# A change to a kernel

A Trainium2 kernel in Tile for eight cores. Each change is traced through the code before it is run; then its result is given, and at the end why.

## The inputs

From the reference program:

~~~python
kernel_name = 'mk_adaln_d1_jaxref_r8_784c1a'
~~~

The reference program's inputs, by name, type and shape, before any split over the cores:

~~~text
L0_attn_x: bfloat16 [4, 512, 128]
L0_attn_Wq: bfloat16 [128, 128]
L0_attn_Wk: bfloat16 [128, 128]
L0_attn_Wv: bfloat16 [128, 128]
L0_attn_Wg: bfloat16 [128, 128]
L0_attn_Wo: bfloat16 [128, 128]
L0_attn_gn_w: bfloat16 [128]
L0_attn_gn_b: bfloat16 [128]
L0_ffn_W1: bfloat16 [8, 128, 256]
L0_ffn_b1: bfloat16 [8, 256]
L0_ffn_W3: bfloat16 [8, 128, 256]
L0_ffn_b3: bfloat16 [8, 256]
L0_ffn_W2: bfloat16 [8, 256, 128]
L0_ffn_b2: bfloat16 [8, 128]
L0_ffn_Wg: bfloat16 [128, 8]
L0_ffn_bg: bfloat16 [8]
L0_ffn_Wf: bfloat16 [128, 128]
L0_ffn_bf: bfloat16 [128]
L0_c: bfloat16 [4, 128]
L0_wmod: bfloat16 [128, 768]
~~~

## The kernel

This version passes the check below.

~~~python
import numpy as np
import ml_dtypes
from concourse import bass, mybir
from concourse.libnrt import PhysicalAddress, get_dma_mask_from_physical, logical_to_physical_core_id
F32 = mybir.dt.float32
BF16 = mybir.dt.bfloat16
ALU = mybir.AluOpType
ACTF = mybir.ActivationFunctionType
PSUM = bass.MemoryType.PSUM
_BD = ("core_a", "core_b")
def input_shard_spec():
    return {
        "L0_attn_x": (_BD, None, None),
        "L0_c": (_BD, None),
    }
def _tables():
    bf = ml_dtypes.bfloat16
    P = np.arange(128)
    head = P // 8
    d = P % 8
    ident = np.eye(128)
    perm = np.zeros((128, 128))
    for h in range(16):
        for i in range(4):
            perm[h * 8 + i + 4, h * 8 + i] = -1.0
            perm[h * 8 + i, h * 8 + i + 4] = 1.0
    same = (head[:, None] == head[None, :]).astype(np.float64)
    b8 = same / 8.0
    cent = ident - b8
    mean = np.full((128, 128), 1.0 / 128.0)
    causal = (P[:, None] % 32 <= np.arange(32)[None, :]).astype(np.float64)
    smask = (((P % 32) // 8)[:, None] == np.arange(4)[None, :]).astype(np.float64)
    con1 = np.concatenate([ident, perm, cent], axis=1)
    con2 = np.concatenate(
        [np.repeat(smask, 32, axis=1), ident - mean, mean, b8] + [causal] * 8 + [same, same], axis=1
    )
    inv = 1.0 / 10000.0 ** (np.arange(0, 8, 2) / 8.0)
    f = inv[d % 4]
    gam = 1.0 - 2.0 ** (-5.0 - head)
    lg = np.log(gam)
    def tab(t, sign, scale):
        ang = t[None, :] * f[:, None]
        w = np.exp(sign * t[None, :] * lg[:, None]) * scale
        return np.stack([np.cos(ang) * w, np.sin(ang) * w], axis=1)
    t = np.arange(256, dtype=np.float64)
    q = tab(t, 1.0, 8 ** -0.5)
    k = tab(t, -1.0, 1.0)
    rope = np.stack([k, q], axis=1).reshape(128, 1024)
    dyn = np.zeros((2, 128, 768))
    dyn[0, :, 0:128] = ident
    dyn[1, :, 128:256] = ident
    pk = tab(t - 256.0, -1.0, 1.0)
    dyn[1, :, 256:] = pk.transpose(2, 1, 0).reshape(128, 512)
    return con1.astype(bf), con2.astype(bf), rope.astype(bf), dyn.reshape(256, 768).astype(bf)
def kernel(tc, ins, outs):
    nc = tc.nc
    con1_np, con2_np, rope_np, dyn_np = _tables()
    con1_d = nc.inline_tensor(con1_np, name="kcon1")
    con2_d = nc.inline_tensor(con2_np, name="kcon2")
    rope_d = nc.inline_tensor(rope_np, name="krope")
    dyn_d = nc.inline_tensor(dyn_np, name="kdyn")
    with tc.tile_pool(name="wp", bufs=1) as wp, tc.tile_pool(name="pp", bufs=1, space=PSUM) as pp:
        def sb(shape, dt, name, tag=None, bufs=None):
            if tag is None:
                return wp.tile(shape, dt, name=name)
            return wp.tile(shape, dt, name=name, tag=tag, bufs=bufs)
        def bank(i, name, shape=(128, 512)):
            return pp.tile(list(shape), F32, name=name, tag="bank%d" % i)
        V, S, G, T = nc.vector, nc.scalar, nc.gpsimd, nc.tensor
        mm = T.matmul
        with tc.manual_schedule():
            x = sb([128, 2, 2, 128], BF16, "x")
            cT = sb([128, 1], BF16, "cT")
            con1 = sb([128, 384], BF16, "con1")
            wmod = sb([128, 768], BF16, "wmod")
            wk = sb([128, 128], BF16, "wk")
            wq = sb([128, 128], BF16, "wq")
            dyn = sb([128, 768], BF16, "dyn")
            rope = sb([128, 2, 2, 256], BF16, "rope")
            wv = sb([128, 128], BF16, "wv")
            wg = sb([128, 128], BF16, "wg")
            con2 = sb([128, 1024], BF16, "con2")
            ld = nc.sync.dma_start
            ld(out=x[:], in_=ins["L0_attn_x"][0].rearrange("(k p j) d -> p k j d", k=2, j=2))
            ld(out=cT[:], in_=ins["L0_c"].rearrange("o d -> d o"))
            ld(out=con1[:], in_=con1_d[:, :])
            ld(out=wv[:], in_=ins["L0_attn_Wv"][:, :])
            ld(out=rope[:].rearrange("p a b c -> p (a b c)"), in_=rope_d[:, :])
            ld(out=con2[:], in_=con2_d[:, :])
            half = S.partition_id() % 2
            S.dma_start(out=dyn[:], in_=dyn_d[bass.ds(half * 128, 128), :])
            S.preload_act_table_set("natural_log_exp_and_others")
            G.dma_start(out=wmod[:], in_=ins["L0_wmod"][:, :])
            G.dma_start(out=wk[:], in_=ins["L0_attn_Wk"][:, :])
            G.dma_start(out=wg[:], in_=ins["L0_attn_Wg"][:, :])
            G.dma_start(out=wq[:], in_=ins["L0_attn_Wq"][:, :])
            ident, perm, cent = con1[:, 0:128], con1[:, 128:256], con1[:, 256:384]
            sel = [dyn[:, 0:128], dyn[:, 128:256]]
            smask = con2[:, 0:128].rearrange("p (s j) -> p s j", s=4)
            cen2, mean2, b8 = con2[:, 128:256], con2[:, 256:384], con2[:, 384:512]
            emask = con2[:, 512:1024]
            same = con2[:, 768:896]
            wo = sb([128, 128], BF16, "wo")
            gnw = sb([128, 1], BF16, "gnw")
            gnb = sb([128, 1], BF16, "gnb")
            fg = sb([128, 8], BF16, "fg")
            b1 = sb([128, 8, 2], BF16, "b1")
            b3 = sb([8, 256], BF16, "b3")
            bgz = sb([128, 8], BF16, "bgz")
            bf = sb([1, 128], BF16, "bf")
            bfz = sb([128, 128], BF16, "bfz")
            b2 = sb([8, 128], BF16, "b2")
            w1 = sb([128, 8, 256], BF16, "w1")
            w3 = sb([128, 8, 256], BF16, "w3")
            w2 = sb([128, 8, 2, 128], BF16, "w2")
            wf = sb([128, 128], BF16, "wf")
            epsc = sb([128, 1], F32, "epsc")
            onec = sb([128, 1], F32, "onec")
            ones = sb([128, 256], BF16, "ones")
            vblk = sb([128, 8, 4, 4, 8], BF16, "vblk")
            V.memset(ones[:], 1.0)
            V.memset(epsc[:], 1e-5)
            V.memset(onec[:], 1.0)
            V.memset(bgz[:], 0.0)
            V.memset(bfz[:], 0.0)
            V.memset(vblk[:], 0.0)
            near = sb([128, 3, 256], BF16, "near")
            far = sb([128, 4, 256], BF16, "far")
            V.memset(near[:], 0.0)
            V.memset(far[:], 0.0)
            b3z = sb([128, 256], BF16, "b3z")
            b1z = sb([128, 256], BF16, "b1z")
            b1r = sb([2, 256], BF16, "b1r")
            G.memset(b1z[:], 0.0)
            sbz = sb([128, 15], BF16, "sbz")
            G.memset(b3z[:], 0.0)
            G.memset(sbz[:], 0.0)
            ld(out=wo[:], in_=ins["L0_attn_Wo"][:, :])
            ld(out=gnb[:], in_=ins["L0_attn_gn_b"].rearrange("(d o) -> d o", o=1))
            ld(out=gnw[:], in_=ins["L0_attn_gn_w"].rearrange("(d o) -> d o", o=1))
            ld(out=wf[:], in_=ins["L0_ffn_Wf"][:, :])
            ld(out=w3[:], in_=ins["L0_ffn_W3"].rearrange("e d h -> d e h"))
            ld(out=w1[:], in_=ins["L0_ffn_W1"].rearrange("e d h -> d e h"))
            ld(out=b3[:], in_=ins["L0_ffn_b3"][:, :])
            ld(out=b1r[:], in_=ins["L0_ffn_b1"][0:2, :])
            ld(out=b1[:], in_=ins["L0_ffn_b1"].rearrange("e (p b) -> p e b", b=2))
            ld(out=fg[:], in_=ins["L0_ffn_Wg"][:, :])
            ld(out=bgz[0:1, :], in_=ins["L0_ffn_bg"].rearrange("(o e) -> o e", o=1))
            ld(out=bf[:], in_=ins["L0_ffn_bf"].rearrange("(o d) -> o d", o=1))
            ld(out=w2[:], in_=ins["L0_ffn_W2"].rearrange("e (p b) o -> p e b o", b=2))
            ld(out=b2[:], in_=ins["L0_ffn_b2"][:, :])
            dum = [bank(2, "dum")]
            def keep_warm(n):
                for _ in range(n):
                    mm(dum[0][:, 0:256], ones[:, 0:128], ones[:], start=True, stop=True, skip_group_check=True)
            keep_warm(14)
            cc = sb([128, 1], F32, "cc")
            ce = sb([128, 3], F32, "ce")
            scf = sb([128, 1], F32, "scf")
            sc = sb([128, 2], BF16, "sc")
            st = sb([128, 4, 6], F32, "st")
            mv = sb([128, 4, 2], F32, "mv")
            x4 = x[:].rearrange("p k j d -> p (k j) d")
            V.tensor_scalar(cc[:], cT[:], -80.0, None, ALU.max)
            S.activation(ce[:, 0:1], cc[:], ACTF.Exp, scale=-1.0)
            lnv = sb([128, 4], F32, "lnv")
            rs = sb([128, 4], F32, "rs")
            def rstd(k):
                S.activation(lnv[:, k::2], mv[:, k::2, 1], ACTF.Ln, bias=epsc[:])
                return lambda: S.activation(rs[:, k::2], lnv[:, k::2], ACTF.Exp, scale=-0.5)
            xn = sb([128, 2, 2, 128], BF16, "xn")
            xn4 = xn[:].rearrange("p k j d -> p (k j) d")
            def norm(t):
                V.tensor_scalar(
                    xn4[:, t, :], x4[:, t, :], mv[:, t, 0:1], rs[:, t:t + 1], ALU.subtract, ALU.mult
                )
            V.bn_stats(st[:, 0, :], x4[:, 0, :])
            V.bn_stats(st[:, 2, :], x4[:, 2, :])
            V.bn_aggr(mv[:, 0, :], st[:, 0, :])
            V.bn_aggr(mv[:, 2, :], st[:, 2, :])
            S.activation(ce[:, 1:2], ce[:, 0:1], ACTF.Ln, bias=onec[:])
            exp02 = rstd(0)
            S.activation(ce[:, 2:3], ce[:, 1:2], ACTF.Exp, scale=-1.0)
            exp02()
            V.bn_stats(st[:, 1, :], x4[:, 1, :])
            V.bn_stats(st[:, 3, :], x4[:, 3, :])
            V.bn_aggr(mv[:, 1, :], st[:, 1, :])
            V.bn_aggr(mv[:, 3, :], st[:, 3, :])
            exp13 = rstd(1)
            exp13()
            V.tensor_tensor(sc[:, 0:1], cc[:], ce[:, 2:3], ALU.mult)
            V.tensor_tensor(scf[:], cc[:], ce[:, 2:3], ALU.mult)
            norm(0)
            norm(2)
            V.tensor_tensor(sc[:, 1:2], scf[:], sc[:, 0:1], ALU.subtract)
            norm(1)
            norm(3)
            pw1 = bank(1, "pw1")
            mm(pw1[:, 0:256], wk[:], con1[:, 0:256], start=True, stop=True)
            keep_warm(2)
            kqT = sb([128, 2, 2, 128], BF16, "kqT")
            pmod = bank(0, "pmod")
            for i, j in enumerate((0, 1, 3, 4)):
                mm(pmod[:, i:i + 1], wmod[:, j * 128:(j + 1) * 128], sc[:, 0:1], start=True, stop=(j not in (1, 4)))
                if j in (1, 4):
                    mm(pmod[:, i:i + 1], ident, ones[:, 0:1], start=False, stop=True)
            mod = sb([128, 4], F32, "mod")
            S.copy(mod[:], pmod[:, 0:4])
            pw2 = bank(7, "pw2")
            keep_warm(2)
            vgT = sb([128, 2, 128], BF16, "vgT")
            S.copy(kqT[:, 0].rearrange("p r d -> p (r d)"), pw1[:, 0:256])
            gabs = sb([128, 129], F32, "gabs")
            gsgn = sb([128, 129], F32, "gsgn")
            gr = sb([128, 129], F32, "gr")
            pxt = [bank(3, "pxt0"), bank(5, "pxt1")]
            pxp = bank(6, "pxp")
            hm = sb([128, 256], BF16, "hm")
            hp = sb([128, 2, 128], BF16, "hp")
            for j in range(2):
                for k in range(2):
                    mm(pxt[j][:, 0:128], xn[:, k, j, :], sel[k], start=(k == 0), stop=(k == 1))
            for j in range(2):
                mm(pxp[:, 128 * j:128 + 128 * j], xn[:, 0, j, :], ident, start=True, stop=True)
            pmg = bank(4, "pmg")
            for k in range(2):
                mm(pmg[:, 0:1], wmod[:, 256:384], sc[:, k:k + 1], start=(k == 0), stop=(k == 1))
            for k in range(2):
                mm(
                    pmg[:, 1:129], sc[:, k:k + 1].to_broadcast([128, 128]), wmod[:, 640:768],
                    start=(k == 0), stop=(k == 1),
                )
            pw1q = bank(1, "pw1q")
            mm(pw1q[:, 0:256], wq[:], con1[:, 0:256], start=True, stop=True)
            mm(pw2[:, 0:128], wv[:], cent, start=True, stop=True)
            mm(pw2[:, 128:256], wg[:], ident, start=True, stop=True)
            S.activation(hm[:, 0::2], pxt[0][:, 0:128], ACTF.Identity, bias=mod[:, 0:1], scale=mod[:, 1:2])
            V.tensor_scalar(hm[:, 1::2], pxt[1][:, 0:128], mod[:, 1:2], mod[:, 0:1], ALU.mult, ALU.add)
            S.activation(gabs[:], pmg[:, 0:129], ACTF.Abs, scale=2.0)
            S.copy(kqT[:, 1].rearrange("p r d -> p (r d)"), pw1q[:, 0:256])
            S.copy(vgT[:].rearrange("p a d -> p (a d)"), pw2[:, 0:256])
            S.activation(
                hp[:].rearrange("p j k -> p (j k)"), pxp[:, 0:256], ACTF.Identity,
                bias=mod[:, 0:1], scale=mod[:, 1:2],
            )
            V.tensor_scalar(gsgn[:], pmg[:, 0:129], 0.0, 0.5, ALU.is_ge, ALU.subtract)
            V.scalar_tensor_tensor(gr[:], gabs[:], 0.5, gsgn[:], ALU.max, ALU.mult)
            keep_warm(2)
            G.tensor_copy(sbz[:, 7:8], mod[:, 2:3])
            xc = sb([128, 4, 128], BF16, "xc")
            for t in range(4):
                G.tensor_scalar(xc[:, t, :], x4[:, t, :], mv[:, t, 0:1], None, ALU.subtract)
            wog = sb([128, 128], BF16, "wog")
            G.tensor_scalar(wog[:], wo[:], gr[:, 0:1], None, ALU.mult)
            pk = bank(4, "pk")
            pq = bank(5, "pq")
            pgt = bank(3, "pgt")
            gcl = sb([128, 256], F32, "gcl")
            for r in range(2):
                mm(pk[:, r * 256:r * 256 + 256], kqT[:, 0, r, :], hm[:], start=True, stop=True)
            for r in range(2):
                mm(pq[:, r * 256:r * 256 + 256], kqT[:, 1, r, :], hm[:], start=True, stop=True)
            pvr = bank(1, "pvr")
            mm(pgt[:, 0:256], vgT[:, 1, :], hm[:], start=True, stop=True)
            graw = sb([128, 256], F32, "graw")
            S.copy(graw[:], pgt[:, 0:256])
            wvs = vgT[:, 0, :].rearrange("p (g s e) -> p g s e", g=4, s=4)
            for c in range(8):
                for s in range(4):
                    mm(
                        pvr[32 * s:32 * s + 32, 32 * c:32 * c + 32], hm[:, 32 * c:32 * c + 32], wvs[:, :, s, :],
                        start=True, stop=True,
                    )
            pkp = bank(6, "pkp")
            for j in range(2):
                mm(
                    pkp[:, j * 256:j * 256 + 256], hp[:, j, :], kqT[:, 0].rearrange("p r d -> p (r d)"),
                    start=True, stop=True,
                )
            pv = bank(7, "pv")
            for j in range(2):
                mm(pv[:, 256 + j * 128:384 + j * 128], hp[:, j, :], vgT[:, 0, :], start=True, stop=True)
            for t in range(2):
                mm(pv[:, t * 128:t * 128 + 128], hm[:, t * 128:t * 128 + 128], vgT[:, 0, :], start=True, stop=True)
            keep_warm(3)
            km = sb([128, 2, 256], BF16, "km")
            kr = sb([128, 256], BF16, "kr")
            kz = sb([128, 8, 4, 32], BF16, "kz")
            qm = sb([128, 2, 256], BF16, "qm")
            qr = sb([128, 256], BF16, "qr")
            V.tensor_tensor(km[:].rearrange("p a b -> p (a b)"), pk[:], rope[:, 0].rearrange("p a b -> p (a b)"), ALU.mult)
            V.tensor_tensor(qm[:].rearrange("p a b -> p (a b)"), pq[:], rope[:, 1].rearrange("p a b -> p (a b)"), ALU.mult)
            V.tensor_tensor(kr[:], km[:, 0, :], km[:, 1, :], ALU.add)
            G.tensor_tensor(qr[:], qm[:, 0, :], qm[:, 1, :], ALU.add)
            V.tensor_tensor(
                kz[:],
                kr[:].rearrange("p (c j) -> p c j", c=8).unsqueeze(2).to_broadcast([128, 8, 4, 32]),
                smask.unsqueeze(1).to_broadcast([128, 8, 4, 32]),
                ALU.mult,
            )
            kp = sb([128, 2, 2, 128], BF16, "kp")
            V.tensor_tensor(kp[:].rearrange("p j r d -> p (j r d)"), pkp[:], dyn[:, 256:768], ALU.mult)
            vt = sb([128, 4, 128], BF16, "vt")
            sg = sb([128, 256], F32, "sg")
            kt = sb([128, 2, 128], BF16, "kt")
            def vcopy(s):
                r = slice(32 * s, 32 * s + 32)
                S.copy(vblk[r, :, :, s, :], pvr[r, 0:256].rearrange("p (c g e) -> p c g e", c=8, g=4))
            vcopy(0)
            vcopy(1)
            S.copy(vt[:].rearrange("p t d -> p (t d)"), pv[:])
            pkt = pp.tile([128, 2, 128], BF16, name="pkt", tag="bank0")
            for t in range(2):
                T.transpose(pkt[:, t, :], kr[:, t * 128:(t + 1) * 128], ident)
            S.copy(kt[:], pkt[:])
            vcopy(2)
            vcopy(3)
            gate = sb([128, 256], F32, "gate")
            gnbf = sb([128, 1], F32, "gnbf")
            gbz = sb([128, 256], BF16, "gbz")
            b1f = sb([128, 8, 2], F32, "b1f")
            G.tensor_copy(gnbf[:], gnb[:])
            G.tensor_scalar(gcl[:], graw[:], -80.0, None, ALU.max)
            psc = [bank(i, "psc%d" % g) for g, i in enumerate((3, 4, 5, 7))]
            for c in range(8):
                for g in range(4):
                    r = slice(32 * g, 32 * g + 32)
                    cs = slice(32 * c, 32 * c + 32)
                    mm(psc[g][:, cs], kz[r, c].rearrange("p s j -> p (s j)"), qr[r, cs], start=True, stop=True)
            for t in range(2):
                for g in range(4):
                    r = slice(32 * g, 32 * g + 32)
                    if t == 1 and g == 3:
                        continue
                    mm(psc[g][:, 256 + t * 128:384 + t * 128], kt[r, t, :], vt[r, t, :], start=True, stop=True)
            pst = bank(0, "pst")
            n = 0
            for j in range(2):
                for r in range(2):
                    mm(pst[:, 0:128], kp[:, j, r, :], vt[:, 2 + j, :], start=(n == 0), stop=(n == 3))
                    n += 1
            pwo = bank(1, "pwo")
            mm(pwo[:, 0:128], wog[:], ident, start=True, stop=True)
            mm(pwo[:, 128:256], wog[:], cen2, start=True, stop=True)
            woL = sb([128, 2, 128], BF16, "woL")
            keep_warm(3)
            at = sb([128, 4, 512], BF16, "at")
            sts = sb([128, 128], BF16, "sts")
            ats3 = sb([128, 384], BF16, "ats3")
            ats2 = sb([128, 512], BF16, "ats2")
            V.tensor_tensor(at[:, 0, :], psc[0][:], emask, ALU.mult)
            S.copy(ats3[:], psc[3][:, 0:384])
            G.tensor_tensor(at[:, 3, 0:384], ats3[:], emask[:, 0:384], ALU.mult)
            S.copy(ats2[:], psc[2][:])
            S.activation(sg[:], gcl[:], ACTF.Exp, scale=-1.0)
            S.activation(sg[:], sg[:], ACTF.Ln, bias=onec[:])
            S.activation(sg[:], sg[:], ACTF.Exp, scale=-1.0)
            V.tensor_tensor(at[:, 1, :], psc[1][:], emask, ALU.mult)
            V.tensor_tensor(at[:, 2, :], ats2[:], emask, ALU.mult)
            V.tensor_tensor(sts[:], pst[:, 0:128], same, ALU.mult)
            V.tensor_tensor(gate[:], gcl[:], sg[:], ALU.mult)
            wfg = sb([128, 128], BF16, "wfg")
            G.tensor_tensor(wfg[:], wf[:], gr[:, 1:129], ALU.mult)
            G.tensor_tensor(bfz[0:1, :], bf[:], gr[0:1, 1:129], ALU.mult)
            G.tensor_scalar(gbz[:], gate[:], gnbf[:], None, ALU.mult)
            pob = bank(6, "po")
            po = pob[:, 0:256]
            for n, gs in enumerate(((0,), (1, 3), (2,))):
                for g in gs:
                    for t in range(2):
                        lo = t * 128 + g * 32 + 32
                        if lo < 256:
                            mm(
                                po[:, lo:256], at[:, g, 256 + t * 128:384 + t * 128], qr[:, lo:256],
                                start=(n == 0 and t == 0), stop=False, skip_group_check=True,
                            )
                if n == 2:
                    mm(po, sts[:], qr[:], start=False, stop=False, skip_group_check=True)
                for g in gs:
                    r = slice(32 * g, 32 * g + 32)
                    for c in range(8):
                        cs = slice(32 * c, 32 * c + 32)
                        mm(
                            po[r, cs], vblk[:, c, g].rearrange("p s e -> p (s e)"), at[:, g, cs],
                            start=False, stop=(n == 2), skip_group_check=True,
                        )
            sq = sb([128, 256], BF16, "sq")
            S.activation(sq[:], po, ACTF.Square)
            S.copy(woL[:].rearrange("p a d -> p (a d)"), pwo[:, 0:256])
            az = sb([128, 256], BF16, "az")
            V.scalar_tensor_tensor(az[:], po, gnw[:], gate[:], ALU.mult, ALU.mult)
            w1v = w1[:].rearrange("p e (h b) -> p e b h", b=2)
            w3v = w3[:].rearrange("p e (h b) -> p e b h", b=2)
            pb = bank(4, "pb")
            def shift3(e):
                mm(
                    pb[0:8, 0:256], sbz[:, 7 - e:15 - e], w3[:, e, :],
                    start=(e == 0), stop=(e == 7), skip_group_check=True,
                )
            for e in range(3):
                shift3(e)
            pfb = bank(7, "pf")
            pf = pfb[:, 0:256].rearrange("p (j d) -> p j d", j=2)
            for j in range(2):
                for k in range(2):
                    mm(pf[:, j, :], sel[k], x[:, k, j, :], start=(j == 0 and k == 0), stop=False, skip_group_check=True)
                mm(pf[:, j, :], ones[:, 0:128], bfz[:], start=False, stop=False, skip_group_check=True)
            pvar = bank(0, "pvar")
            mm(pvar[:, 0:256], b8, sq[:], start=True, stop=True)
            pwf = bank(5, "pwf")
            w2T = sb([128, 4, 128], BF16, "w2T")
            w2g = sb([128, 2, 2, 128], BF16, "w2g")
            for i in range(4):
                mm(pwf[:, i * 128:i * 128 + 128], w2[:, 6 + i // 2, i % 2, :], ident, start=True, stop=True)
            for e in range(3, 8):
                shift3(e)
            lv = sb([128, 256], F32, "lv")
            rz = sb([128, 256], BF16, "rz")
            S.activation(lv[:], pvar[:, 0:256], ACTF.Ln, bias=epsc[:])
            S.activation(rz[:], lv[:], ACTF.Exp, scale=-0.5)
            z = sb([128, 256], BF16, "z")
            V.tensor_tensor(z[:], az[:], rz[:], ALU.mult)
            V.tensor_tensor(b3z[0:8, :], pb[0:8, 0:256], b3[:], ALU.add)
            pxc = bank(1, "pxc")
            xcv = pxc[:, 0:256].rearrange("d (p j) -> d j p", j=2)
            for j in range(2):
                for k in range(2):
                    mm(
                        xcv[:, j, :], xc[:, 2 * k + j, :], sel[k],
                        start=(j == 0 and k == 0), stop=False, skip_group_check=True,
                    )
            mm(pxc[:, 0:256], woL[:, 1, :], gbz[:], start=False, stop=False, skip_group_check=True)
            S.copy(w2T[:].rearrange("p i h -> p (i h)"), pwf[:])
            mm(pxc[:, 0:256], woL[:, 1, :], z[:], start=False, stop=True, skip_group_check=True)
            pwg = bank(5, "pwg")
            for i in range(4):
                mm(pwg[:, i * 128:i * 128 + 128], w2T[:, i, :], wfg[:], start=True, stop=True)
            for j in range(2):
                mm(pf[:, j, :], gbz[:, j::2], woL[:, 0, :], start=False, stop=False, skip_group_check=True)
                mm(pf[:, j, :], z[:, j::2], woL[:, 0, :], start=False, stop=False, skip_group_check=True)
            sq2 = sb([128, 256], BF16, "sq2")
            S.activation(sq2[:], pxc[:, 0:256], ACTF.Square)
            ax = sb([128, 256], BF16, "ax")
            V.tensor_scalar(ax[:], pxc[:, 0:256], mod[:, 3:4], None, ALU.mult)
            V.tensor_copy(w2g[:].rearrange("p e b d -> p (e b d)"), pwg[:])
            pv2 = bank(6, "pv2")
            mm(pv2[:, 0:256], mean2, sq2[:], start=True, stop=True)
            b1v = b1z[:].rearrange("p (h b) -> p b h", b=2)
            b3v = b3z[:].rearrange("p (h b) -> p b h", b=2)
            p1s, p3s, h3s, us, hss = {}, {}, {}, {}, {}
            def bias3(e):
                p3 = p3s[e] = bank(3 + 2 * (e % 2), "p3")
                for b in range(2):
                    mm(
                        p3[:, b * 256:b * 256 + 256], b3v[:, b, :], ident[:, e:e + 1].to_broadcast([128, 256]),
                        start=(b == 0), stop=False, skip_group_check=True,
                    )
            def bias1(e):
                p1 = p1s[e] = bank(4 + 2 * (e % 2), "p1")
                for b in range(2):
                    mm(
                        p1[:, b * 256:b * 256 + 256], b1v[:, b, :], ident[:, e:e + 1].to_broadcast([128, 256]),
                        start=(b == 0), stop=False, skip_group_check=True,
                    )
            bias3(0)
            pb2 = bank(2, "pb2")
            for e in range(2):
                mm(
                    pb2[0:2, 0:256], sbz[:, 7 - e:9 - e], w1[:, e, :],
                    start=(e == 0), stop=False, skip_group_check=True,
                )
            for e in range(2, 8):
                for b in range(2):
                    i = 256 + 2 * e + b
                    mm(
                        pb2[:, i:i + 1], w1v[:, e, b, :], sbz[:, 7:8],
                        start=False, stop=True, skip_group_check=True,
                    )
            l2 = sb([128, 256], F32, "l2")
            r2 = sb([128, 256], BF16, "r2")
            S.activation(l2[:], pv2[:, 0:256], ACTF.Ln, bias=epsc[:])
            S.activation(r2[:], l2[:], ACTF.Exp, scale=-0.5)
            S.preload_act_table_set("silu_and_others")
            h2 = sb([128, 256], BF16, "h2")
            V.tensor_tensor(h2[:], ax[:], r2[:], ALU.mult)
            bias3(1)
            V.tensor_tensor(
                b1f[:, 2:8].rearrange("p e b -> p (e b)"), pb2[:, 260:272],
                b1[:, 2:8].rearrange("p e b -> p (e b)"), ALU.add,
            )
            V.tensor_tensor(b1z[0:2, :], pb2[0:2, 0:256], b1r[:], ALU.add)
            pmx = bank(0, "pmx")
            def up3(e):
                for b in range(2):
                    mm(
                        p3s[e][:, b * 256:b * 256 + 256], w3v[:, e, b, :], h2[:],
                        start=False, stop=(b == 1), skip_group_check=True,
                    )
            def up1(e):
                pre = e < 2
                if not pre:
                    p1s[e] = bank(4 + 2 * (e % 2), "p1")
                for b in range(2):
                    mm(
                        p1s[e][:, b * 256:b * 256 + 256], w1v[:, e, b, :], h2[:],
                        start=not pre, stop=True, skip_group_check=True,
                    )
            def h3copy(e, eng=None):
                h3 = h3s[e] = sb([128, 2, 256], BF16, "h3", tag="h3", bufs=3)
                (eng or S.copy)(h3[:].rearrange("p b k -> p (b k)"), p3s[e][:])
            def umul(e, bs=(0, 1)):
                if 0 in bs:
                    us[e] = sb([128, 2, 256], BF16, "u", tag="u", bufs=3)
                if e < 2:
                    V.tensor_tensor(
                        us[e][:].rearrange("p b k -> p (b k)"), p1s[e][:], h3s[e][:].rearrange("p b k -> p (b k)"),
                        ALU.mult,
                    )
                    return
                for b in bs:
                    sl = slice(b * 256, b * 256 + 256)
                    V.scalar_tensor_tensor(
                        us[e][:, b, :], p1s[e][:, sl], b1f[:, e, b:b + 1], h3s[e][:, b, :], ALU.add, ALU.mult
                    )
            def act(e, bs=None):
                if bs is None or bs == 0:
                    hss[e] = sb([128, 2, 256], BF16, "hs", tag="hs", bufs=3)
                if bs is None:
                    S.activation(hss[e][:], us[e][:], ACTF.Silu)
                else:
                    S.activation(hss[e][:, bs, :], us[e][:, bs, :], ACTF.Silu)
            ess, pes = {}, {}
            def down(e):
                if e % 2 == 0:
                    pes[e // 2] = bank(1 + (e // 2) % 2, "pe")
                pe = pes[e // 2][:].rearrange("p (e j d) -> p e j d", e=2, j=2)
                for j in range(2):
                    for b in range(2):
                        mm(pe[:, e % 2, j, :], hss[e][:, b, j::2], w2[:, e, b, :], start=(b == 0), stop=(b == 1))
            def evac(i, eng, part=None):
                if not part:
                    ess[i] = sb([128, 2, 2, 128], BF16, "es", tag="es", bufs=3)
                o = ess[i][:].rearrange("p e j d -> p (e j d)")
                sl = slice(0, 512) if part is None else slice(part * 256, part * 256 + 256)
                eng(o[:, sl], pes[i][:, sl])
            dgs = {}
            def diag(i):
                dg = dgs[i] = sb([128, 2, 2, 128], BF16, "dg", tag="dg", bufs=3)
                for j in range(2):
                    G.tensor_tensor(
                        dg[:, :, j, :],
                        wgt[:, j, 2 * i:2 * i + 2].unsqueeze(2).to_broadcast([128, 2, 128]),
                        ident.unsqueeze(1).to_broadcast([128, 2, 128]),
                        ALU.mult,
                    )
            def mix(i):
                for e in range(2):
                    for j in range(2):
                        mm(
                            pmx[:, j * 128:j * 128 + 128], ess[i][:, e, j, :], dgs[i][:, e, j, :],
                            start=False, stop=(i == 2 and e == 1), skip_group_check=True,
                        )
            hws = {}
            def scale(e, b, eng):
                if b == 0:
                    hws[e] = sb([128, 2, 256], BF16, "hw%d" % e)
                eng.tensor_tensor(hws[e][:, b, :], hss[e][:, b, :], wb[:, e - 6, :], ALU.mult)
            def last(e, bs=(0, 1)):
                for b in bs:
                    for j in range(2):
                        mm(
                            pf[:, j, :], hws[e][:, b, j::2], w2g[:, e - 6, b, :],
                            start=False, stop=(e == 7 and b == 1), skip_group_check=True,
                        )
            mx = sb([128, 2, 8], F32, "mx")
            dl = sb([128, 2, 8], F32, "dl")
            keep = sb([128, 2, 8], F32, "keep")
            th = sb([128, 2, 8], F32, "th")
            den = sb([128, 2, 8], F32, "den")
            ee = sb([128, 2, 8], F32, "ee")
            ssum = sb([128, 2], F32, "ssum")
            wgt = sb([128, 2, 8], BF16, "wgt")
            wT = sb([8, 256], BF16, "wT")
            pwt = pmx[0:8, 0:256]
            wb = sb([128, 2, 256], BF16, "wb")
            pwb = [
                bk[:, 256:512].rearrange("h (p j) -> h j p", j=2) for bk in (pmx, pfb)
            ]
            up3(0)
            up3(1)
            bias1(0)
            up1(0)
            bias1(1)
            up1(1)
            plb = bank(2, "pl")
            pl = plb[:, 0:16].rearrange("p (j e) -> p j e", j=2)
            for j in range(2):
                mm(pl[:, j, :], h2[:, j::2], fg[:], start=(j == 0), stop=False, skip_group_check=True)
                mm(
                    pl[:, j, :], sbz[:, 7:8].to_broadcast([128, 128]), fg[:],
                    start=False, stop=False, skip_group_check=True,
                )
                mm(pl[:, j, :], ones[:, 0:128], bgz[:], start=False, stop=True, skip_group_check=True)
            h3copy(0, V.tensor_copy)
            h3copy(1)
            umul(0)
            bias3(2)
            up3(2)
            umul(1)
            up1(2)
            act(0)
            bias3(3)
            up3(3)
            for j in range(2):
                V.max(mx[:, j, :], pl[:, j, :])
            V.tensor_tensor(dl[:], pl, mx[:, :, 0:1].to_broadcast([128, 2, 8]), ALU.subtract)
            V.tensor_tensor(keep[:], pl, mx[:, :, 1:2].to_broadcast([128, 2, 8]), ALU.is_ge)
            h3copy(2)
            S.activation(th[:], dl[:], ACTF.Tanh, scale=0.5)
            G.tensor_scalar(den[:], th[:], -1.0, 1.0, ALU.mult, ALU.add)
            G.tensor_scalar(th[:], th[:], 1.0, None, ALU.add)
            act(1)
            down(0)
            up1(3)
            umul(2, (0,))
            V.reciprocal(den[:], den[:])
            umul(2, (1,))
            G.tensor_tensor(ee[:], th[:], den[:], ALU.mult)
            G.tensor_tensor(keep[:], ee[:], keep[:], ALU.mult)
            bias3(4)
            up3(4)
            h3copy(3)
            act(2)
            down(1)
            up1(4)
            umul(3, (0,))
            V.reduce_sum(ssum[:], ee[:], axis=mybir.AxisListType.X)
            umul(3, (1,))
            V.reciprocal(ssum[:], ssum[:])
            for j in range(2):
                G.tensor_scalar(wgt[:, j, :], keep[:, j, :], ssum[:, j:j + 1], None, ALU.mult)
            evac(0, V.tensor_copy)
            for i in range(3):
                diag(i)
            bias3(5)
            up3(5)
            h3copy(4)
            act(3)
            down(2)
            up1(5)
            umul(4)
            for j in range(2):
                mm(pwt[:, j * 128:j * 128 + 128], wgt[:, j, :], ident, start=(j == 0), stop=True, skip_group_check=True)
            for e in range(2):
                for j in range(2):
                    mm(
                        pwb[e][:, j, :], wgt[:, j, 6 + e:7 + e].to_broadcast([128, 128]), ident,
                        start=False, stop=True, skip_group_check=True,
                    )
            bias3(6)
            up3(6)
            h3copy(5)
            act(4)
            down(3)
            up1(6)
            umul(5)
            S.copy(wb[:, 1, :], pfb[:, 256:512])
            evac(1, V.tensor_copy)
            bias3(7)
            up3(7)
            h3copy(6)
            S.copy(wT[:], pwt)
            act(5)
            down(4)
            up1(7)
            umul(6)
            S.copy(wb[:, 0, :], pmx[:, 256:512])
            h3copy(7)
            evac(2, V.tensor_copy, 0)
            act(6)
            down(5)
            umul(7)
            mm(pmx[:, 0:256], b2[:], wT[:], start=True, stop=False, skip_group_check=True)
            mix(0)
            mix(1)
            evac(2, V.tensor_copy, 1)
            scale(6, 0, G)
            act(7, 0)
            act(7, 1)
            mix(2)
            scale(6, 1, V)
            scale(7, 0, V)
            scale(7, 1, V)
            mxs = sb([128, 256], BF16, "mxs")
            yo = sb([128, 256], BF16, "yo")
            S.copy(mxs[:], pmx[:, 0:256])
            last(6)
            last(7, (0,))
            for j in range(2):
                mm(pf[:, j, :], mxs[:, j * 128:j * 128 + 128], wfg[:], start=False, stop=False, skip_group_check=True)
            last(7, (1,))
            S.copy(yo[:], pfb[:, 0:256])
        ov = outs[0].rearrange("b (h p j) d -> p (b h) (j d)", h=2, j=2)
        nc.sync.dma_start(out=ov[:, 0, :], in_=yo[:])
        with tc.collective(replica_groups=[list(range(8))], shared_outs=[near[:], far[:]], sems=2) as cc_:
            def route(arm, rank):
                phys = [
                    logical_to_physical_core_id(arm.logical - arm.logical % 8 + r, arm.node_id_4, trn_type="TRN2")
                    for r in (rank, 0)
                ]
                return phys[1], get_dma_mask_from_physical(*phys)
            for arm in tc.SwitchCoreId([mybir.EngineType.Pool], n=256):
                rank = arm.logical % 8
                if rank == 0:
                    cc_.wait_entry_barrier(synchronizes=[near[:], far[:]])
                    for sem, dst, ranks in ((0, near, range(1, 4)), (1, far, range(4, 8))):
                        total = sum(route(arm, r)[1].bit_count() for r in ranks)
                        cc_.wait_inc(cc_.sems[sem], total, acquire=[dst[:]])
                else:
                    phys, mask = route(arm, rank)
                    pa = PhysicalAddress.from_phys(phys)
                    dst, slot, sem = (near, rank - 1, 0) if rank < 4 else (far, rank - 4, 1)
                    cc_.remote_dma(
                        dst[:, slot, :], yo[:], remote_sem=cc_.sems[sem], pid=pa.pnc, routing_id=pa.rid,
                        dma_engine_mask=mask,
                    )
        nc.sync.dma_start(out=ov[:, 1:4, :], in_=near[:])
        nc.scalar.dma_start(out=ov[:, 4:8, :], in_=far[:])
~~~

## The check

Each version is built for the chip and then run in the instruction-level simulator with its race detector on. The run must end, and the outputs must be finite and agree with the reference within bounds. A version can fail by a data race, a semaphore race, a deadlock, NaN or inf, wrong values, a read of memory that it has not written, or a refusal by the build. The simulator fills memory that was never written with NaN and refuses most reads of bytes that still belong to an earlier tile. Tile gives a tile its slot at its first write; tiles of one tag take their slots in the order in which the code first writes them, while other ready work may be reordered; a deadlock over slots is found when the kernel is built.

## Change 1, to the kernel above

~~~diff
--- before.py
+++ after.py
@@ -207,9 +207,7 @@
             mod = sb([128, 4], F32, "mod")
             S.copy(mod[:], pmod[:, 0:4])
             pw2 = bank(7, "pw2")
-            keep_warm(2)
             vgT = sb([128, 2, 128], BF16, "vgT")
-            S.copy(kqT[:, 0].rearrange("p r d -> p (r d)"), pw1[:, 0:256])
             gabs = sb([128, 129], F32, "gabs")
             gsgn = sb([128, 129], F32, "gsgn")
             gr = sb([128, 129], F32, "gr")
@@ -222,7 +220,7 @@
                     mm(pxt[j][:, 0:128], xn[:, k, j, :], sel[k], start=(k == 0), stop=(k == 1))
             for j in range(2):
                 mm(pxp[:, 128 * j:128 + 128 * j], xn[:, 0, j, :], ident, start=True, stop=True)
-            pmg = bank(4, "pmg")
+            pmg = bank(0, "pmg")
             for k in range(2):
                 mm(pmg[:, 0:1], wmod[:, 256:384], sc[:, k:k + 1], start=(k == 0), stop=(k == 1))
             for k in range(2):
@@ -235,6 +233,7 @@
             mm(pw2[:, 0:128], wv[:], cent, start=True, stop=True)
             mm(pw2[:, 128:256], wg[:], ident, start=True, stop=True)
             S.activation(hm[:, 0::2], pxt[0][:, 0:128], ACTF.Identity, bias=mod[:, 0:1], scale=mod[:, 1:2])
+            S.copy(kqT[:, 0].rearrange("p r d -> p (r d)"), pw1[:, 0:256])
             V.tensor_scalar(hm[:, 1::2], pxt[1][:, 0:128], mod[:, 1:2], mod[:, 0:1], ALU.mult, ALU.add)
             S.activation(gabs[:], pmg[:, 0:129], ACTF.Abs, scale=2.0)
             S.copy(kqT[:, 1].rearrange("p r d -> p (r d)"), pw1q[:, 0:256])
@@ -282,7 +281,7 @@
                 mm(pv[:, 256 + j * 128:384 + j * 128], hp[:, j, :], vgT[:, 0, :], start=True, stop=True)
             for t in range(2):
                 mm(pv[:, t * 128:t * 128 + 128], hm[:, t * 128:t * 128 + 128], vgT[:, 0, :], start=True, stop=True)
-            keep_warm(3)
+            keep_warm(2)
             km = sb([128, 2, 256], BF16, "km")
             kr = sb([128, 256], BF16, "kr")
             kz = sb([128, 8, 4, 32], BF16, "kz")
@@ -321,6 +320,16 @@
             b1f = sb([128, 8, 2], F32, "b1f")
             G.tensor_copy(gnbf[:], gnb[:])
             G.tensor_scalar(gcl[:], graw[:], -80.0, None, ALU.max)
+            w1v = w1[:].rearrange("p e (h b) -> p e b h", b=2)
+            w3v = w3[:].rearrange("p e (h b) -> p e b h", b=2)
+            pb = bank(2, "pb")
+            def shift3(e):
+                mm(
+                    pb[0:8, 0:256], sbz[:, 7 - e:15 - e], w3[:, e, :],
+                    start=(e == 0), stop=(e == 7), skip_group_check=True,
+                )
+            shift3(0)
+            shift3(1)
             psc = [bank(i, "psc%d" % g) for g, i in enumerate((3, 4, 5, 7))]
             for c in range(8):
                 for g in range(4):
@@ -343,7 +352,8 @@
             mm(pwo[:, 0:128], wog[:], ident, start=True, stop=True)
             mm(pwo[:, 128:256], wog[:], cen2, start=True, stop=True)
             woL = sb([128, 2, 128], BF16, "woL")
-            keep_warm(3)
+            for e in range(2, 5):
+                shift3(e)
             at = sb([128, 4, 512], BF16, "at")
             sts = sb([128, 128], BF16, "sts")
             ats3 = sb([128, 384], BF16, "ats3")
@@ -389,15 +399,7 @@
             S.copy(woL[:].rearrange("p a d -> p (a d)"), pwo[:, 0:256])
             az = sb([128, 256], BF16, "az")
             V.scalar_tensor_tensor(az[:], po, gnw[:], gate[:], ALU.mult, ALU.mult)
-            w1v = w1[:].rearrange("p e (h b) -> p e b h", b=2)
-            w3v = w3[:].rearrange("p e (h b) -> p e b h", b=2)
-            pb = bank(4, "pb")
-            def shift3(e):
-                mm(
-                    pb[0:8, 0:256], sbz[:, 7 - e:15 - e], w3[:, e, :],
-                    start=(e == 0), stop=(e == 7), skip_group_check=True,
-                )
-            for e in range(3):
+            for e in range(5, 8):
                 shift3(e)
             pfb = bank(7, "pf")
             pf = pfb[:, 0:256].rearrange("p (j d) -> p j d", j=2)
@@ -412,15 +414,19 @@
             w2g = sb([128, 2, 2, 128], BF16, "w2g")
             for i in range(4):
                 mm(pwf[:, i * 128:i * 128 + 128], w2[:, 6 + i // 2, i % 2, :], ident, start=True, stop=True)
-            for e in range(3, 8):
-                shift3(e)
+            for e in range(2):
+                mm(
+                    pb[0:2, 256:512], sbz[:, 7 - e:9 - e], w1[:, e, :],
+                    start=False, stop=(e == 1), skip_group_check=True,
+                )
             lv = sb([128, 256], F32, "lv")
             rz = sb([128, 256], BF16, "rz")
             S.activation(lv[:], pvar[:, 0:256], ACTF.Ln, bias=epsc[:])
             S.activation(rz[:], lv[:], ACTF.Exp, scale=-0.5)
+            V.tensor_tensor(b3z[0:8, :], pb[0:8, 0:256], b3[:], ALU.add)
+            V.tensor_tensor(b1z[0:2, :], pb[0:2, 256:512], b1r[:], ALU.add)
             z = sb([128, 256], BF16, "z")
             V.tensor_tensor(z[:], az[:], rz[:], ALU.mult)
-            V.tensor_tensor(b3z[0:8, :], pb[0:8, 0:256], b3[:], ALU.add)
             pxc = bank(1, "pxc")
             xcv = pxc[:, 0:256].rearrange("d (p j) -> d j p", j=2)
             for j in range(2):
@@ -463,17 +469,12 @@
                         start=(b == 0), stop=False, skip_group_check=True,
                     )
             bias3(0)
-            pb2 = bank(2, "pb2")
-            for e in range(2):
-                mm(
-                    pb2[0:2, 0:256], sbz[:, 7 - e:9 - e], w1[:, e, :],
-                    start=(e == 0), stop=False, skip_group_check=True,
-                )
+            bias1(0)
             for e in range(2, 8):
                 for b in range(2):
-                    i = 256 + 2 * e + b
+                    i = 252 + 2 * e + b
                     mm(
-                        pb2[:, i:i + 1], w1v[:, e, b, :], sbz[:, 7:8],
+                        pvar[:, i:i + 1], w1v[:, e, b, :], sbz[:, 7:8],
                         start=False, stop=True, skip_group_check=True,
                     )
             l2 = sb([128, 256], F32, "l2")
@@ -484,11 +485,11 @@
             h2 = sb([128, 256], BF16, "h2")
             V.tensor_tensor(h2[:], ax[:], r2[:], ALU.mult)
             bias3(1)
+            bias1(1)
             V.tensor_tensor(
-                b1f[:, 2:8].rearrange("p e b -> p (e b)"), pb2[:, 260:272],
+                b1f[:, 2:8].rearrange("p e b -> p (e b)"), pvar[:, 256:268],
                 b1[:, 2:8].rearrange("p e b -> p (e b)"), ALU.add,
             )
-            V.tensor_tensor(b1z[0:2, :], pb2[0:2, 0:256], b1r[:], ALU.add)
             pmx = bank(0, "pmx")
             def up3(e):
                 for b in range(2):
@@ -587,10 +588,8 @@
                 bk[:, 256:512].rearrange("h (p j) -> h j p", j=2) for bk in (pmx, pfb)
             ]
             up3(0)
+            up1(0)
             up3(1)
-            bias1(0)
-            up1(0)
-            bias1(1)
             up1(1)
             plb = bank(2, "pl")
             pl = plb[:, 0:16].rearrange("p (j e) -> p j e", j=2)
~~~

### Trace

1. Hunks in order.
 - (a) A `keep_warm(2)` goes, and `S.copy(kqT[:, 0]..., pw1[:, 0:256])` leaves its place before the `pxt` matmuls.
 - (b) `pmg` moves from bank 4 to bank 0.
 - (c) The `kqT[:, 0]` copy returns after the `hm[:, 0::2]` activation.
 - (d) `keep_warm(3)` becomes 2.
 - (e) `w1v`, `w3v`, `pb` (now bank 2) and `shift3` are defined earlier; `shift3(0)` and `shift3(1)` run before `psc`.
 - (f) `keep_warm(3)` gives way to `shift3(2..4)`.
 - (g) The old definitions go; `shift3(5..7)` follow `az`.
 - (h) Two `w1` matmuls write `pb[0:2, 256:512]`; the `b3z` and `b1z` adds come before `z`.
 - (i) `pb2` goes; `bias1(0)` follows `bias3(0)`; twelve columns go to `pvar` at `252 + 2 * e + b`.
 - (j) `bias1(1)` is earlier; `b1f` reads `pvar[:, 256:268]`.
 - (k) The order becomes `up3(0)`, `up1(0)`, `up3(1)`, `up1(1)`.

2. Bank 1, hunks (a) and (c). `pw1` is written by `mm(pw1[:, 0:256], wk[:], ...)`. `mm(pw1q[:, 0:256], wq[:], ...)` uses the same tag with one slot, and in the text it now precedes the last read of `pw1`. Does this close a cycle? The `pw1q` matmul needs the slot, so it waits for the copy into `kqT[:, 0]`. That copy sits on ScalarE behind `S.copy(mod...)` and the `hm[:, 0::2]` activation. The activation needs `pxt[0]` and `mod`. The `pxt` matmuls stand before `pw1q` on TensorE, and `mod` needs `pmod`, earlier still. `pmg`, also before `pw1q`, needs only `S.copy(mod...)`. Nothing on ScalarE up to the copy needs `pw1q` or `pw2`.

3. The dependency chain is therefore acyclic: `pxt`, `hm` even columns, `kqT[:, 0]` copy, release of `pw1`, `pw1q`. TensorE stalls at `pw1q` while ScalarE advances. The block is under `tc.manual_schedule()`, whose body is not printed. A builder that insisted on one global order over all engines would find `pw1` unreleased at `pw1q`. Per-engine order, with other ready work allowed to proceed, resolves it. The printed lines show no cycle; some risk stays with this place.

4. Does the later copy harm `kqT` readers? The first reader is `mm(pk..., kqT[:, 0, r, :], hm[:])`, after the copy in text, so the write still comes first. `hm[:, 1::2]` on VectorE is independent of it.

5. Bank 0, hunk (b). The sequence is now `pmod`, `pmg`, `pkt`, `pst`, `pvar`, `pmx`. `pmod` has one reader, `S.copy(mod[:], pmod[:, 0:4])`, before the first `pmg` matmul. `pmg` is read by `gabs` and `gsgn`, both before the `pkt` transposes. Inside `pmg`, the second start clears bits only; column 0 is complete and its data stays. Bank 4 goes directly to `pk`, with nothing left to wait for.

6. Bank 2, hunks (d) to (h). Is `dum` written after `pb` exists? The remaining calls are `keep_warm(14)`, 2, 2 and 2, the last after `pv`, before `shift3(0)`. No later call remains, and `dum` has no reader. So `pb` takes the slot after TensorE's own writes.

7. Sources of the early `shift3`. `w3` is loaded by `ld(out=w3[:], ...)` in the load list, and `sbz[:, 7:8]` is filled by `G.tensor_copy(sbz[:, 7:8], mod[:, 2:3])` before `xc`. Both writes precede `shift3(0)` in text. A late `w3` only stalls TensorE. The loads depend on no PSUM tile.

8. Accumulation in `pb`. `shift3(0)` has `start=True` with partitions 0 to 7, so it clears quadrant 0 of the whole bank; the Trainium skill's PSUM page states that a first matmul clears the bits of the full 2 KiB bank over the quadrants written. Trips e=1, e=4 and e=7 add into columns 0:256, using `sbz[:, 7 - e:15 - e]`, that is 6:14, 3:11 and 0:8, so column 7 lands on row e. All eight occur: 0 and 1, 2 to 4, 5 to 7.

9. The `w1` matmuls then write columns 256:512 with `start=False`. For e=0 the bits are clear there, so it overwrites; for e=1 it adds. `sbz[:, 7:9]` gives row 0 and `sbz[:, 6:8]` row 1. The unwanted rows receive zeros because the other `sbz` columns are zero. `b1z[0:2, :]` reads `pb[0:2, 256:512]`, which matches. Both adds stand after the last `pb` write, and tracking by bank orders them.

10. Could moving those adds ahead of `z` block TensorE? They wait for the `w1` matmuls, which follow `pwf`. `pwf` in bank 5 needs `S.copy(ats2[:], psc[2][:])`, long issued. `pvar` needs `sq`. None of these needs `z`, whose first consumer is the second `pxc` product. No cycle.

11. `pvar` reuse, hunk (i). The variance matmul has `start=True` over 128 partitions, clears all quadrants, and sets bits for columns 0:256. The new writes go from e=2, b=0: 256, through e=4, b=1: 261, to e=7, b=1: 267. The bits are clear, one matmul each, so each overwrites. `b1f` reads 256:268, twelve columns in order. The `lv` read of `pvar[:, 0:256]` precedes these writes, so the same-bank access is ordered. `pmx` is first written at `pwt`, after the `b1f` add.

12. Bank 4 and bank 6. `bias1(0)` takes bank 4 after `psc[1]`, last read by `at[:, 1, :]`. `bias1(1)` takes bank 6 after `pv2`, read by `l2`, which stands earlier in text. `b1z` is filled before either. Within `bias1`, b=0 clears the bank, b=1 overwrites clear columns, and `up1` with `start=not pre` false adds the product. The bank 6 wait for `l2` needs only `pv2`, already issued.

13. Hunk (k) and the tail. `plb` takes bank 2 after `pb`, whose last reader is the `b1z` add. `h3copy` and `umul` still follow both `up` pairs. All names, including `bias1` and `w1v`, are defined before use.

14. Weighing. Data, bits, indices and lifetimes all agree. The riskiest new access is the `pw1` read placed after the first write of `pw1q`; it closes because the `hm[:, 0::2]` activation ahead of that copy needs only `pxt[0]` and `mod`. A build deadlock there is the one alternative. The forecast is a pass with reservation.

Verdict before the run: it passes the check (chance of passing: 66 in 100).

### Result

The version read memory that it had not written, or went out of bounds.

~~~text
concourse.bass_interp.WorkerFailure: Worker process crashed during simulation: 1 (exit code 1), 2 (exit code 1), 3 (exit code 1), 4 (exit code 1), 5 (exit code 1), 6 (exit code 1), 7 (exit code 1), 8 (exit code 1)
Worker 1 raised RuntimeError: Attempt to read data for psum tensor pmx_573 (id: 35) accessed memory that's potentially conflicting with
- pvar_498 (line 68, id: 26)
(The other workers' errors are in this exception's `raised`, and on stderr.)
~~~

## Trying a fix

The message says that a read through `pmx` (bank 0) met bytes still owned by `pvar`. The reads are likely the accumulating `pwb[0]` matmuls. The change puts twelve full-height columns at `pvar[:, i:i + 1]`, `i = 252 + 2 * e + b`, so columns 256 to 267 get their written-bits set in all four quadrants. The first `pmx` write, `pwt`, covers partitions 0 to 7, so its start clears quadrant 0 only. `pwb[0]` then covers columns 256:512 with `start=False` and adds onto the old sums in partitions 32 to 127. A repair can clear those bits first. Starting at `pwb[0]`, `j == 0`, does it: `pwt` is complete and keeps its data, and `b2` restarts columns 0:256. `pwb[1]` must not start, since `pf` still accumulates in bank 7.

~~~diff
--- before.py
+++ after.py
@@ -655,5 +655,5 @@
                     mm(
                         pwb[e][:, j, :], wgt[:, j, 6 + e:7 + e].to_broadcast([128, 128]), ident,
-                        start=False, stop=True, skip_group_check=True,
+                        start=(e == 0 and j == 0), stop=True, skip_group_check=True,
                     )
             bias3(6)
~~~

The start at `e == 0 and j == 0` clears bank 0 in all quadrants; `j == 1` then overwrites its alternate columns, as `xcv` already does in bank 1. The clear leaves the data of `pwt` for `wT`, as the second start in `pmg` leaves column 0. Bank 7 keeps its bits. No tile, wait or slot is added. The remaining risk is a later fault hidden by this one, though the lines after this place are unchanged. Chance of passing: 91 in 100.

The patched version passed the check.

The pass confirms that a start at `pwb[0]`, `j == 0`, clears what the added columns left in bank 0; the patched version was not run on a chip. The patch cures the fault and gives up nothing of the change, with no order added. The twelve columns could instead go to `pb` after both adds, with a start on the first, since `pl` then starts on 128 partitions; this was not run. The message does not name the refused access, but the patch alters only the start flag of the first `pwb[0]` matmul, so the pass bears out the try's reading.

## Why change 1 failed

The deciding rule is in the Trainium skill's PSUM page: a first matmul clears the bank's bits only over the quadrants it writes, and a later one adds where a bit is set. Before the change, `pvar`'s start cleared the bank in all quadrants and nothing set bits beyond column 255 before `pwb[0]`.

By that rule a chip running the failing version would be harmed (not run): `wb[:, 0, 0:12]` on partitions 32 to 127 would hold sums with stale terms, raising no error.

The trace in hindsight. Step 11 went wrong. It checked that the bits were clear for `pvar`'s new columns, then closed the next tenant with "`pmx` is first written at `pwt`, after the `b1f` add". That settles order only; whether this first write resets the whole bank was left unchecked.

In the passing kernel the same twelve columns lay in `pb2`, in bank 2, whose next tenant `pl` starts on 128 partitions, so bits left there did no harm.

Step 14's "Data, bits, indices and lifetimes all agree" is therefore false. The deadlock named there as the alternative is no fault: the patched version keeps the same `pw1` and `pw1q` order.

To carry over. When a change makes matmuls write more columns or quadrants of a PSUM bank, follow the bank through its later tenants and check, quadrant by quadrant, that a start-flagged matmul clears the added bits before any matmul with `start=False` that is meant to overwrite there.
